# A change to a kernel

A Trainium2 kernel in Tile. Each change is traced through the code before it is run; then its result is given, and at the end why.

## The inputs

From the reference program:

~~~python
kernel_name = 'mk_hybrid_d1_jaxref_r4_5aaeb0'
~~~

The reference program's inputs, by name, type and shape:

~~~text
L0_attn_a_x: float32 [2, 2048, 256]
L0_attn_a_w_in: float32 [768, 256]
L0_attn_a_b_in: float32 [768]
L0_attn_a_w_out: float32 [256, 256]
L0_attn_a_b_out: float32 [256]
L0_attn_b_Wq: float32 [256, 256]
L0_attn_b_bq: float32 [256]
L0_attn_b_Wk: float32 [256, 256]
L0_attn_b_bk: float32 [256]
L0_attn_b_Wv: float32 [256, 256]
L0_attn_b_bv: float32 [256]
L0_attn_b_temperature: float32 [16, 1, 1]
L0_ffn_W_fc: float32 [1024, 256]
L0_ffn_W_proj: float32 [256, 1024]
~~~

## The kernel

This version passes the check below.

~~~python
from contextlib import ExitStack
import concourse.bass as bass
import concourse.tile as tile
from concourse import mybir
from concourse.masks import make_identity
from concourse._compat import with_exitstack
F32 = mybir.dt.float32
BF16 = mybir.dt.bfloat16
AF = mybir.ActivationFunctionType
ALU = mybir.AluOpType
AX = mybir.AxisListType
PSUM = bass.MemoryType.PSUM
DRAM = bass.MemoryType.DRAM
P = 128
NB = 2
T = 2048
D = 256
H = 16
DH = 16
F = 1024
GB = 4
EPS = 1e-5
GROUPS = [(0, 0, 4), (0, 4, 4), (0, 8, 4), (0, 12, 4), (1, 0, 4), (1, 4, 4), (1, 8, 4), (1, 12, 2), (1, 14, 2)]
PREP = [(b, t, 4) for b in range(NB) for t in range(0, T // P, 4)]
PR, PM, PO = 3, 1, 1
SB = 6
GAP = 2
RATIO = 0.55
RATES = (1.7, 3.8), (2.2, 4.8)
LOG = 1
AHEAD = 300
@with_exitstack
def hybrid_kernel(ctx: ExitStack, tc: tile.TileContext, x, wq, wk, wv, bq, bk, bv, wo, bo,
                  Wq, bq2, Wk, bk2, Wv, bv2, temp, wfc, wproj, out):
    nc = tc.nc
    V, S, G, PE = nc.vector, nc.scalar, nc.gpsimd, nc.tensor
    cp = ctx.enter_context(tc.tile_pool(name="const", bufs=1))
    sp = ctx.enter_context(tc.tile_pool(name="s", bufs=1))
    gp = ctx.enter_context(tc.tile_pool(name="g", bufs=1))
    dp = ctx.enter_context(tc.tile_pool(name="d", bufs=1, space=DRAM))
    pr = ctx.enter_context(tc.tile_pool(name="pr", bufs=PR, space=PSUM))
    pm = ctx.enter_context(tc.tile_pool(name="pm", bufs=PM, space=PSUM))
    po = ctx.enter_context(tc.tile_pool(name="po", bufs=PO, space=PSUM))
    ident = cp.tile([P, P], F32, name="ident")
    make_identity(nc, ident)
    mhalf = cp.tile([P, GB], F32, name="mhalf")
    G.memset(mhalf, -0.5)
    def add(out, a, b):
        G.tensor_tensor(out, a, b, ALU.add)
    def wload(w, n, name, eng=nc.sync):
        k = w.shape[0] // P
        t = cp.tile([P, k, n], F32, name=name)
        eng.dma_start(t, w.rearrange("(k p) n -> p k n", p=P))
        return t
    def colbias(b, name):
        t = cp.tile([P, 2], F32, name=name)
        nc.sync.dma_start(t, b.rearrange("(m p) -> p m", p=P))
        return t
    def rowbias(bs, name):
        t = cp.tile([P, len(bs) * D], F32, name=name)
        for i, b in enumerate(bs):
            nc.sync.dma_start(t[:, i * D:(i + 1) * D], b.partition_broadcast(P))
        return t
    xf = x.rearrange("b t d -> (b t) d")
    of = out.rearrange("b t d -> (b t) d")
    x0 = [sp.tile([P, 2, GB, D], F32, tag="s", bufs=SB, name=f"x0_{i}") for i in range(2)]
    for gl in range(4):
        (nc.sync, S)[gl % 2].dma_start(x0[gl // 2][:, gl % 2], xf[gl * 512:(gl + 1) * 512, :].rearrange(
            "(t p) d -> p t d", p=P))
    wk_s, wq_s = wload(wk, D, "wk_s"), wload(wq, D, "wq_s")
    bk_s, bq_s = colbias(bk, "bk_s"), colbias(bq, "bq_s")
    wv_s = wload(wv, D, "wv_s", S)
    bv_s = rowbias([bv], "bv_s")
    wo_s = wload(wo, D, "wo_s", S)
    bo_s = rowbias([bo], "bo_s")
    wfc_s = wload(wfc, F, "wfc_s", S)
    wproj_s = wload(wproj, D, "wproj_s", S)
    wkv_s = cp.tile([P, 2, 2 * D], F32, name="wkv_s")
    S.dma_start(wkv_s[:, :, 0:D], Wk.rearrange("(k p) n -> p k n", p=P))
    S.dma_start(wkv_s[:, :, D:2 * D], Wv.rearrange("(k p) n -> p k n", p=P))
    wq2_s = wload(Wq, D, "wq2_s", S)
    bkv_s = rowbias([bk2, bv2], "bkv_s")
    bq2_s = colbias(bq2, "bq2_s")
    ntemp = cp.tile([P, H], F32, name="ntemp")
    nc.sync.dma_start(ntemp, temp.rearrange("h a b -> (h a b)").partition_broadcast(P))
    G.tensor_scalar(ntemp, ntemp, -1.0, 1.0, ALU.mult, ALU.mult)
    qk_d = [dp.tile([2, H, 3, DH, T], BF16, name=f"qk_d{b}") for b in range(NB)]
    v_d = dp.tile([NB * T, D], F32, name="v_d")
    def norm(X, xh, nb, nm):
        st = gp.tile([P, GB, 6], F32, tag="st", bufs=2, name=f"st_{nm}")
        mv = gp.tile([P, GB, 2], F32, tag="mv", bufs=2, name=f"mv_{nm}")
        rs = gp.tile([P, 2, GB], F32, tag="rs", bufs=2, name=f"rs_{nm}")
        for t in range(nb):
            V.bn_stats(st[:, t, :], X[:, t, :])
        for t in range(nb):
            V.bn_aggr(mv[:, t, :], st[:, t, :])
        G.tensor_scalar(rs[:, 0, 0:nb], mv[:, 0:nb, 1], EPS, 1.0, ALU.add, ALU.mult)
        G.tensor_tensor(rs[:, 1, 0:nb], rs[:, 0, 0:nb], mhalf[:, 0:nb], ALU.pow)
        G.tensor_scalar(rs[:, 0, 0:nb], mv[:, 0:nb, 0], -1.0, 1.0, ALU.mult, ALU.mult)
        for t in range(nb):
            vec().tensor_scalar(xh[:, t, :], X[:, t, :], rs[:, 0, t:t + 1], rs[:, 1, t:t + 1], ALU.add, ALU.mult)
    def psum(nm):
        return pm.tile([P, 512], F32, tag="pm", name=f"ps_{nm}")
    def transposed(xh, xT, nb, nm):
        for c in range(2):
            ps = psum(f"t{nm}_{c}")
            for t in range(nb):
                PE.transpose(ps[:, t * P:(t + 1) * P], xh[:, t, c * P:(c + 1) * P], ident)
            S.copy(xT[:, c, 0:nb * P], ps[:, 0:nb * P])
            yield .11 * nb, 0
    def new_xT(nm):
        return gp.tile([P, 2, GB * P], F32, tag="xT", bufs=2, name=f"xT_{nm}")
    def split(src, nm, eng):
        parts = gp.tile([P, 3, 512], BF16, tag="parts", bufs=2, name=f"parts_{nm}")
        rem = gp.tile([P, 512], F32, tag="rem", bufs=1, name=f"rem_{nm}")
        eng.tensor_scalar(parts[:, 0, :], src, 1.0, 1.0, ALU.mult, ALU.mult)
        eng.tensor_tensor(rem, src, parts[:, 0, :], ALU.subtract)
        eng.tensor_scalar(parts[:, 1, :], rem, 1.0, 1.0, ALU.mult, ALU.mult)
        eng.tensor_tensor(parts[:, 2, :], rem, parts[:, 1, :], ALU.subtract)
        return parts
    def rows_of(dram, b, t0, nb):
        r = (b * T // P + t0) * P
        return dram[r:r + nb * P, :].rearrange("(t p) d -> p t d", p=P)
    def proj_qk(b, t0, i, m, xT, eng, pool=psum):
        w, bb = ((wk_s, bk_s), (wq_s, bq_s))[i]
        nm = f"qk{b}_{t0}_{m}_{i}"
        ps = pool(nm)
        for c in range(2):
            PE.matmul(ps[:, 0:512], w[:, c, m * P:(m + 1) * P], xT[:, c, :], start=(c == 0), stop=(c == 1))
        qf = gp.tile([P, 512], F32, tag="qf", bufs=2, name=f"qf_{nm}")
        S.activation(qf, ps[:, 0:512], AF.Identity, bias=bb[:, m:m + 1])
        parts = split(qf, nm, eng)
        for r in range(3):
            nc.sync.dma_start(qk_d[b][i, m * 8:(m + 1) * 8, r, :, t0 * P:t0 * P + 512], parts[:, r, :])
    def proj_v(b, t0, t2, xT):
        ps = psum(f"v{b}_{t0}_{t2}")
        for t in range(2):
            tt = t2 * 2 + t
            for c in range(2):
                PE.matmul(ps[:, t * D:(t + 1) * D], xT[:, c, tt * P:(tt + 1) * P], wv_s[:, c, :],
                          start=(c == 0), stop=(c == 1))
        vs = gp.tile([P, 2, D], F32, tag="qf", bufs=2, name=f"vs_{b}_{t0}_{t2}")
        S.copy(vs.rearrange("p t d -> p (t d)"), ps)
        for t in range(2):
            add(vs[:, t, :], vs[:, t, :], bv_s)
        nc.sync.dma_start(rows_of(v_d, b, t0 + 2 * t2, 2), vs)
    def prep_a(b, t0):
        nm = f"a{b}_{t0}"
        X = gp.tile([P, GB, D], F32, tag="xa", bufs=2, name=f"xa_{nm}")
        nc.sync.dma_start(X, rows_of(xf, b, t0, 4))
        norm(X, X, 4, nm)
        yield 0, 3.7
        xT = new_xT(nm)
        yield from transposed(X, xT, 4, nm)
        for i in range(2):
            for m in range(2):
                proj_qk(b, t0, i, m, xT, G)
                yield 1.7, 3.6
        for t2 in range(2):
            proj_v(b, t0, t2, xT)
            yield 1.7, 1.4
    def rest_a(xT0):
        for t0 in range(0, 16, 4):
            proj_qk(0, t0, 0, 1, xT0[:, t0 // 2:t0 // 2 + 2, :], G)
            yield 1.7, 3.6
        for t0 in range(0, 16, 4):
            for m in range(2):
                if (t0, m) != (0, 0):
                    proj_qk(0, t0, 1, m, xT0[:, t0 // 2:t0 // 2 + 2, :], G)
                    yield 1.7, 3.6
        for t0 in range(0, 16, 4):
            for t2 in range(2):
                proj_v(0, t0, t2, xT0[:, t0 // 2:t0 // 2 + 2, :])
                yield 1.7, 1.4
    def row(lhsT, rhs, scale, ma, nm):
        s_ = sp.tile([P, T], F32, tag="s", bufs=SB, name=f"s_{nm}")
        for hf in range(2):
            ps = pr.tile([P, 1024], F32, tag="pr", name=f"psr_{nm}_{hf}")
            for c in range(2):
                at[0] = PE.matmul(ps[:, c * 512:(c + 1) * 512], lhsT,
                                  rhs[:, hf * 1024 + c * 512:hf * 1024 + (c + 1) * 512], start=True, stop=True)
            V.tensor_scalar(s_[:, hf * 1024:(hf + 1) * 1024], ps, scale, None, ALU.mult, ALU.min,
                            accum_out=ma[:, hf:hf + 1])
        return s_
    def row_pair(rows, scale, nm):
        ma = sp.tile([P, 2, 2], F32, tag="ma", bufs=4, name=f"ma_{nm}")
        mn = sp.tile([P, 2], F32, tag="mn", bufs=4, name=f"mn_{nm}")
        s2 = [row(rows[r][0], rows[r][1], scale, ma[:, r, :], f"{nm}_{r}") for r in range(2)]
        V.tensor_tensor(mn, ma[:, :, 0], ma[:, :, 1], ALU.min)
        for r in range(2):
            S.activation(s2[r], s2[r], AF.Exp, bias=mn[:, r:r + 1], scale=-1.0, accum_out=rows[r][2])
        return s2
    def load_rep_inner(dst, src):
        nc.sync.dma_start(dst[0:48], src)
        nc.sync.dma_start(dst[48:96], src)
        nc.sync.dma_start(dst[96:128], src[0:32])
    def load_rep_outer(dst, src):
        for i, p in enumerate((0, 0, 0, 1, 1, 1, 2, 2)):
            nc.sync.dma_start(dst[i * 16:(i + 1) * 16], src[p * 16:(p + 1) * 16])
    def attn_a(g):
        b, t0, nb = GROUPS[g]
        R = gp.tile([P, GB, H], F32, tag="R", bufs=3, name=f"R_{g}")
        st[g] = R
        rows = []
        for h in range(H):
            kst = sp.tile([P, T], BF16, tag="stk", bufs=6, name=f"kst_{g}_{h}")
            load_rep_inner(kst, qk_d[b][0, h].rearrange("r d t -> (r d) t"))
            qst = sp.tile([P, 512], BF16, tag="qst", bufs=3, name=f"qst_{g}_{h}")
            load_rep_outer(qst[:, 0:nb * P],
                           qk_d[b][1, h].rearrange("r d t -> (r d) t")[:, t0 * P:(t0 + nb) * P])
            for t in range(nb):
                rows.append((qst[:, t * P:(t + 1) * P], kst, R[:, t, h:h + 1]))
                if len(rows) == 2:
                    row_pair(rows, -0.25, f"a{g}_{h}_{t}")
                    rows = []
                    yield
    def post_a(g):
        b, t0, nb = GROUPS[g]
        R = st[g]
        ri = gp.tile([P, GB, H], F32, tag="ri", bufs=2, name=f"ri_{g}")
        V.reciprocal(ri[:, 0:nb], R[:, 0:nb])
        vec().tensor_tensor(ri[:, 0:nb], ri[:, 0:nb], R[:, 0:nb], ALU.mult)
        o = gp.tile([P, GB, D], F32, tag="xa", bufs=2, name=f"o_{g}")
        nc.sync.dma_start(o[:, 0:nb], rows_of(v_d, b, t0, nb))
        xr = gp.tile([P, GB, D], F32, tag="xr", bufs=4, name=f"xr_{g}")
        st[g] = xr
        nc.sync.dma_start(xr[:, 0:nb], rows_of(xf, b, t0, nb))
        for t in range(nb):
            ov = o[:, t, :].rearrange("p (h d) -> p h d", d=DH)
            vec().tensor_tensor(ov, ov, ri[:, t, :].unsqueeze(2).to_broadcast([P, H, DH]), ALU.mult)
        yield 0, .7 * nb
        oT = new_xT(f"o{g}")
        yield from transposed(o, oT, nb, f"o{g}")
        for t2 in range(nb // 2):
            ps = psum(f"o{g}_{t2}")
            for t in range(2):
                tt = t2 * 2 + t
                for c in range(2):
                    PE.matmul(ps[:, t * D:(t + 1) * D], oT[:, c, tt * P:(tt + 1) * P], wo_s[:, c, :],
                              start=(c == 0), stop=(c == 1))
            os_ = gp.tile([P, 2, D], F32, tag="qf", bufs=2, name=f"os_{g}_{t2}")
            S.copy(os_.rearrange("p t d -> p (t d)"), ps)
            for t in range(2):
                add(os_[:, t, :], os_[:, t, :], bo_s)
            xv = xr[:, t2 * 2:t2 * 2 + 2, :]
            add(xv, xv, os_)
            yield 1.7, 2.5
    def ffn(g, k):
        nb = GROUPS[g][2]
        nm = f"{k}_{g}"
        w = nb * P
        xr = st[g]
        xh = gp.tile([P, GB, D], F32, tag="xh", bufs=1, name=f"xh_{nm}")
        norm(xr, xh, nb, f"f{nm}")
        yield 0, 1.5 + .54 * nb
        xT = new_xT(f"f{nm}")
        yield from transposed(xh, xT, nb, f"f{nm}")
        h = gp.tile([P, F // P, 512], F32, tag="h", bufs=1, name=f"h_{nm}")
        for f in range(F // P):
            ps = psum(f"h{nm}_{f}")
            for c in range(2):
                PE.matmul(ps[:, 0:w], wfc_s[:, c, f * P:(f + 1) * P], xT[:, c, 0:w], start=(c == 0), stop=(c == 1))
            rl = gp.tile([P, 512], F32, tag="rl", bufs=2, name=f"rl_{nm}_{f}")
            S.activation(rl[:, 0:w], ps[:, 0:w], AF.Relu)
            vec().tensor_tensor(h[:, f, 0:w], rl[:, 0:w], rl[:, 0:w], ALU.mult)
            yield .43 * nb, .31 * nb
        for t2 in range(nb // 2):
            ps = psum(f"y{nm}_{t2}")
            for t in range(2):
                tt = t2 * 2 + t
                for f in range(F // P):
                    PE.matmul(ps[:, t * D:(t + 1) * D], h[:, f, tt * P:(tt + 1) * P], wproj_s[:, f, :],
                              start=(f == 0), stop=(f == F // P - 1))
                    if f % 4 == 3 and (t, f) != (1, F // P - 1):
                        yield 1.7, 0, True
            y = gp.tile([P, 512], F32, tag="y", bufs=2, name=f"y_{nm}_{t2}")
            S.copy(y, ps)
            acc = gp.tile([P, 512], F32, tag="acc", bufs=1, name=f"acc_{nm}_{t2}")
            mem = gp.tile([P, 512], F32, tag="mem", bufs=1, name=f"mem_{nm}_{t2}")
            spk = gp.tile([P, 512], F32, tag="spk", bufs=1, name=f"spk_{nm}_{t2}")
            vec().tensor_scalar(acc, y, 1.0, None, ALU.is_gt)
            yield 1.7, 1.5
            for k in range(4):
                e = vec()
                e.tensor_scalar(mem, y if k == 0 else mem, 0.9, 1.0, ALU.mult, ALU.mult)
                e.tensor_tensor(mem, mem, y, ALU.add)
                e.tensor_tensor(mem, mem, acc if k == 0 else spk, ALU.subtract)
                e.tensor_scalar(spk, mem, 1.0, None, ALU.is_gt)
                e.tensor_tensor(acc, acc, spk, ALU.add)
                yield 0, 5.5
            vec().tensor_scalar(acc, acc, 0.2, 1.0, ALU.mult, ALU.mult)
            xv = xr[:, t2 * 2:t2 * 2 + 2, :].rearrange("p t d -> p (t d)")
            add(xv, xv, acc)
            yield 0, 1.7
    def prep_b(g):
        nb = GROUPS[g][2]
        xr = st[g]
        xh = gp.tile([P, GB, D], F32, tag="xh", bufs=1, name=f"xhb_{g}")
        norm(xr, xh, nb, f"b{g}")
        yield 0, 1.5 + .54 * nb
        xT = new_xT(f"b{g}")
        yield from transposed(xh, xT, nb, f"b{g}")
        qT = gp.tile([P, 2, 512], F32, tag="qT", bufs=2, name=f"qT_{g}")
        kv_d = []
        for t in range(nb):
            nm = f"b{g}_{t}"
            ps = psum(f"kv{nm}")
            for c in range(2):
                PE.matmul(ps, xT[:, c, t * P:(t + 1) * P], wkv_s[:, c, :], start=(c == 0), stop=(c == 1))
            kv = gp.tile([P, 512], F32, tag="qf", bufs=2, name=f"kv_{nm}")
            S.copy(kv, ps)
            add(kv, kv, bkv_s)
            parts = split(kv, nm, vec())
            kd = dp.tile([2, 3, P, D], BF16, tag="kvd", bufs=12, name=f"kvd_{nm}")
            for i in range(2):
                nc.sync.dma_start(kd[i].rearrange("r p d -> p r d"), parts[:, :, i * D:(i + 1) * D])
            kv_d.append(kd)
            yield 1.7, 4.7
        for m in range(2):
            ps = psum(f"q2{g}_{m}")
            for c in range(2):
                PE.matmul(ps[:, 0:nb * P], wq2_s[:, c, m * P:(m + 1) * P], xT[:, c, 0:nb * P],
                          start=(c == 0), stop=(c == 1))
            S.activation(qT[:, m, 0:nb * P], ps[:, 0:nb * P], AF.Identity, bias=bq2_s[:, m:m + 1])
            yield .43 * nb, 0
        sb[g] = kv_d, qT
    def attn_b(g):
        b, t0, nb = GROUPS[g]
        kv_d, qT = sb[g]
        xr = st[g]
        for t in range(nb):
            hd = t0 + t
            kst = sp.tile([P, T], BF16, tag="stk", bufs=6, name=f"kb_{g}_{t}")
            vst = sp.tile([P, T], BF16, tag="stk", bufs=6, name=f"vb_{g}_{t}")
            rows = kv_d[t].rearrange("i r (d j) c -> i (r d) (j c)", d=DH)
            load_rep_outer(kst, rows[0])
            load_rep_inner(vst, rows[1])
            acc = po.tile([P, 512], F32, tag="po", name=f"po_{g}_{t}")
            rr = sp.tile([P, 2 * 8], F32, tag="rr", bufs=2, name=f"rr_{g}_{t}")
            ri = sp.tile([P, 2 * 8], F32, tag="rri", bufs=2, name=f"rri_{g}_{t}")
            qb = qT[:, :, t * P:(t + 1) * P].rearrange("p m (d j) -> p m d j", j=8)
            def outs(j, e2):
                nm = f"b{g}_{t}_{j}"
                qs = sp.tile([P, 2, 2, DH], F32, tag="qs", bufs=3, name=f"qs_{nm}")
                with tc.high_priority(AHEAD):
                    V.reciprocal(ri[:, 2 * j:2 * j + 2], rr[:, 2 * j:2 * j + 2])
                    G.tensor_tensor(qs, qb[:, :, :, j].unsqueeze(2).to_broadcast([P, 2, 2, DH]),
                                    ri[:, 2 * j:2 * j + 2].unsqueeze(2).unsqueeze(3).to_broadcast([P, 2, 2, DH]),
                                    ALU.mult)
                for r in range(2):
                    w = qs[:, r].rearrange("p u d -> p (u d)")
                    for c in range(4):
                        PE.matmul(acc[32 * c:32 * (c + 1), :], w, e2[r][:, c * 512:(c + 1) * 512],
                                  start=(j == 0 and r == 0), stop=(j == 7 and r == 1))
            def last():
                ob = gp.tile([P, 512], F32, tag="ob", bufs=2, name=f"ob_{g}_{t}")
                S.copy(ob, acc)
                od = dp.tile([DH, T], F32, tag="od", bufs=4, name=f"od_{g}_{t}")
                for c in range(4):
                    nc.sync.dma_start(od[:, c * 512:(c + 1) * 512], ob[32 * c:32 * c + DH, :])
                ot = gp.tile([P, D], F32, tag="ot", bufs=2, name=f"ot_{g}_{t}")
                nc.sync.dma_start(ot, od.rearrange("d (j c) -> (d j) c", c=D))
                add(xr[:, t, :], xr[:, t, :], ot)
            held = []
            for j in range(8):
                e2 = row_pair([(kst[:, (2 * j + r) * P:(2 * j + r + 1) * P], vst, rr[:, 2 * j + r:2 * j + r + 1])
                               for r in range(2)], ntemp[:, hd:hd + 1], f"b{g}_{t}_{j}")
                held.append((j, e2))
                if j > 0:
                    outs(*held.pop(0))
                if j == 7:
                    outs(*held.pop(0))
                    last()
                yield
    def store(g):
        b, t0, nb = GROUPS[g]
        nc.sync.dma_start(rows_of(of, b, t0, nb), st[g][:, 0:nb])
        yield 0, 0
    st, sb, at = {}, {}, [None]
    hot = [True]
    def vec():
        return V if hot[0] else G
    def add(out, a, b):
        vec().tensor_tensor(out, a, b, ALU.add)
    xT0 = gp.tile([P, F // P, 512], F32, tag="h", bufs=1, name="xT0")
    def wide(nm):
        return pr.tile([P, 1024], F32, tag="pr", name=f"ps_{nm}")
    for gl in range(4):
        X = x0[gl // 2][:, gl % 2]
        hot[0] = False
        norm(X, X, 4, f"a0_{gl}")
        hot[0] = True
        ps = wide(f"t0_{gl}")
        for c in range(2):
            for t in range(4):
                PE.transpose(ps[:, c * 512 + t * P:c * 512 + (t + 1) * P], X[:, t, c * P:(c + 1) * P], ident)
        S.copy(xT0[:, 2 * gl:2 * gl + 2, :].rearrange("p c t -> p (c t)"), ps)
        for i in range(2 if gl == 0 else 1):
            proj_qk(0, 4 * gl, i, 0, xT0[:, 2 * gl:2 * gl + 2, :], V, wide)
    hot[0] = False
    class Lane:
        def __init__(self):
            self.jobs, self.held = [], False
        def ready(self):
            return bool(self.jobs) and self.jobs[0].ready()
        def step(self):
            job = self.jobs[0]
            cost = job.step()
            self.held = bool(cost) and len(cost) > 2
            if cost is None:
                self.jobs.pop(0)
            return cost or (0, 0)
    feeding = [None]
    class Job:
        def __init__(self, *stages, done=None):
            self.stages, self.done, self.wait = list(stages), done, 0
        def ready(self):
            if self.wait > now[0]:
                return False
            return not self.stages or not self.stages[0][1] or feeding[0] in (None, self)
        def step(self):
            if not self.stages:
                if self.done:
                    self.done()
                return None
            gen, feed = self.stages[0]
            if feed:
                feeding[0] = self
            cost = next(gen, None)
            if cost is None:
                self.stages.pop(0)
                self.wait = now[0] + GAP
                if feed:
                    feeding[0] = None
                return 0, 0
            return cost
    now = [0]
    main, side = Lane(), Lane()
    ready_b = {}
    side.jobs.append(Job((rest_a(xT0), True)))
    for b, t0, _ in PREP[4:]:
        side.jobs.append(Job((prep_a(b, t0), False)))
    def stage2(g):
        def done():
            ready_b[g] = now[0] + GAP
        return Job((post_a(g), False), (ffn(g, 1), True), (prep_b(g), False), done=done)
    def work(budget):
        while (main.jobs or side.jobs) and min(budget) > 0:
            lane = main if main.held else side if side.held else main if main.ready() else side
            if not (lane.held or lane.ready()):
                return
            if at[0] is not None:
                with tc.issue_after(at[0].ins):
                    cost = lane.step()
            else:
                cost = lane.step()
            budget[0] -= cost[0]
            budget[1] -= cost[1]
    n = len(GROUPS)
    a_g = b_g = 0
    gen_a = gen_b = None
    budget = [0, 0]
    credit = 0
    while b_g < n:
        if gen_b is None and ready_b.get(b_g, 1 << 30) <= now[0]:
            gen_b = attn_b(b_g)
        if gen_a is None and a_g < n:
            gen_a = attn_a(a_g)
        if gen_a is not None and gen_b is not None:
            credit += RATIO
            pick_b = credit >= 1
            credit -= pick_b
        else:
            pick_b = gen_b is not None
        now[0] += 1
        if pick_b:
            if next(gen_b, 0) == 0:
                gen_b = None
                side.jobs.append(Job((ffn(b_g, 2), True), (store(b_g), False)))
                b_g += 1
                continue
        elif gen_a is not None:
            if next(gen_a, 0) == 0:
                gen_a = None
                main.jobs.append(stage2(a_g))
                a_g += 1
                continue
        rate = RATES[0] if a_g < n else RATES[1]
        for i in range(2):
            budget[i] = min(budget[i] + rate[i], 2 * rate[i])
        if LOG:
            print(now[0], "B" if pick_b else "A" if gen_a else "-", a_g, b_g, len(main.jobs), len(side.jobs), [round(x, 1) for x in budget])
        work(budget)
    hot[0] = True
    while main.jobs or side.jobs:
        now[0] += GAP
        work([1e9, 1e9])
_INS = ["x", "wq", "wk", "wv", "bq", "bk", "bv", "wo", "bo", "Wq", "bq2", "Wk", "bk2", "Wv", "bv2", "temp",
        "wfc", "wproj"]
def kernel(L0_attn_a_x, L0_attn_a_w_in, L0_attn_a_b_in, L0_attn_a_w_out, L0_attn_a_b_out, L0_attn_b_Wq,
           L0_attn_b_bq, L0_attn_b_Wk, L0_attn_b_bk, L0_attn_b_Wv, L0_attn_b_bv, L0_attn_b_temperature,
           L0_ffn_W_fc, L0_ffn_W_proj):
    import numpy as np
    import concourse.bacc as bacc
    from concourse.bass_utils import run_bass_kernel_spmd
    w = np.asarray(L0_attn_a_w_in).reshape(H, 3, DH, D)
    b = np.asarray(L0_attn_a_b_in).reshape(H, 3, DH)
    arrays = {
        "x": L0_attn_a_x,
        "wq": w[:, 0].reshape(D, D).T, "wk": w[:, 1].reshape(D, D).T, "wv": w[:, 2].reshape(D, D).T,
        "bq": b[:, 0].reshape(D), "bk": b[:, 1].reshape(D), "bv": b[:, 2].reshape(D),
        "wo": np.asarray(L0_attn_a_w_out).T, "bo": L0_attn_a_b_out,
        "Wq": L0_attn_b_Wq, "bq2": L0_attn_b_bq, "Wk": L0_attn_b_Wk, "bk2": L0_attn_b_bk,
        "Wv": L0_attn_b_Wv, "bv2": L0_attn_b_bv, "temp": L0_attn_b_temperature,
        "wfc": np.asarray(L0_ffn_W_fc).T, "wproj": np.asarray(L0_ffn_W_proj).T,
    }
    nc = bacc.Bacc("TRN2", target_bir_lowering=False, num_devices=1)
    ins, args = {}, []
    for name in _INS:
        a = np.ascontiguousarray(arrays[name])
        ins[f"in_{name}"] = a
        args.append(nc.dram_tensor(f"in_{name}", a.shape, mybir.dt.from_np(a.dtype), kind="ExternalInput").ap())
    args.append(nc.dram_tensor("out_0", (NB, T, D), F32, kind="ExternalOutput").ap())
    with tile.TileContext(nc, schedule_with_timeline_sim=True) as tc:
        hybrid_kernel(tc, *args)
    r = run_bass_kernel_spmd(nc, [ins], core_ids=[0])
    return r.results[0]["out_0"]
~~~

## The check

Each version is built for the chip and then run in the instruction-level simulator with its race detector on. The run must end, and the outputs must be finite and agree with the reference within bounds. A version can fail by a data race, a semaphore race, a deadlock, NaN or inf, wrong values, a read of memory that it has not written, or a refusal by the build. The simulator fills memory that was never written with NaN and refuses most reads of bytes that still belong to an earlier tile. Tile gives a tile its slot at its first write; tiles of one tag take their slots in the order in which the code first writes them, while other ready work may be reordered; a deadlock over slots is found when the kernel is built. The race detector takes semaphore waits and drains, with what follows from them, as order. Queue order serves between TensorE's matmuls and transposes, except in the row-tile case below; on another engine it does not order a compute instruction's write after an earlier compute instruction's read, whatever the distance. It also counts as data races, when nothing orders them, two engines on one PSUM bank and 32-partition quadrant, reads included; two matmuls from different row tiles of one tiling mode into one bank and quadrant; and two Pool instructions in which different Q7 cores both read or both write the same 16 partitions, the cores being counted from each operand's start partition. A wait on an engine's compute instruction covers its earlier compute instructions. Most reads of SBUF or PSUM bytes last written under another tensor's name are refused, padding included.

## Change 1, to the kernel above

~~~diff
--- before.py
+++ after.py
@@ -23,11 +23,13 @@
 GROUPS = [(0, 0, 4), (0, 4, 4), (0, 8, 4), (0, 12, 4), (1, 0, 4), (1, 4, 4), (1, 8, 4), (1, 12, 2), (1, 14, 2)]
 PREP = [(b, t, 4) for b in range(NB) for t in range(0, T // P, 4)]
 PR, PM, PO = 3, 1, 1
-SB = 6
+SB, XR, STK = 7, 3, 6
 GAP = 2
 RATIO = 0.55
 RATES = (1.7, 3.8), (2.2, 4.8)
-LOG = 1
+CAP = 0.5
+LATE = 4, 6
+LOG = 0
 AHEAD = 300
 @with_exitstack
 def hybrid_kernel(ctx: ExitStack, tc: tile.TileContext, x, wq, wk, wv, bq, bk, bv, wo, bo,
@@ -127,11 +129,14 @@
         ps = pool(nm)
         for c in range(2):
             PE.matmul(ps[:, 0:512], w[:, c, m * P:(m + 1) * P], xT[:, c, :], start=(c == 0), stop=(c == 1))
+            if c == 0:
+                yield .86, 0, True
         qf = gp.tile([P, 512], F32, tag="qf", bufs=2, name=f"qf_{nm}")
         S.activation(qf, ps[:, 0:512], AF.Identity, bias=bb[:, m:m + 1])
         parts = split(qf, nm, eng)
         for r in range(3):
             nc.sync.dma_start(qk_d[b][i, m * 8:(m + 1) * 8, r, :, t0 * P:t0 * P + 512], parts[:, r, :])
+        yield .86, 3.6
     def proj_v(b, t0, t2, xT):
         ps = psum(f"v{b}_{t0}_{t2}")
         for t in range(2):
@@ -139,11 +144,14 @@
             for c in range(2):
                 PE.matmul(ps[:, t * D:(t + 1) * D], xT[:, c, tt * P:(tt + 1) * P], wv_s[:, c, :],
                           start=(c == 0), stop=(c == 1))
+            if t == 0:
+                yield .86, 0, True
         vs = gp.tile([P, 2, D], F32, tag="qf", bufs=2, name=f"vs_{b}_{t0}_{t2}")
         S.copy(vs.rearrange("p t d -> p (t d)"), ps)
         for t in range(2):
             add(vs[:, t, :], vs[:, t, :], bv_s)
         nc.sync.dma_start(rows_of(v_d, b, t0 + 2 * t2, 2), vs)
+        yield .86, 1.4
     def prep_a(b, t0):
         nm = f"a{b}_{t0}"
         X = gp.tile([P, GB, D], F32, tag="xa", bufs=2, name=f"xa_{nm}")
@@ -154,42 +162,40 @@
         yield from transposed(X, xT, 4, nm)
         for i in range(2):
             for m in range(2):
-                proj_qk(b, t0, i, m, xT, G)
-                yield 1.7, 3.6
+                yield from proj_qk(b, t0, i, m, xT, G)
         for t2 in range(2):
-            proj_v(b, t0, t2, xT)
-            yield 1.7, 1.4
+            yield from proj_v(b, t0, t2, xT)
     def rest_a(xT0):
         for t0 in range(0, 16, 4):
-            proj_qk(0, t0, 0, 1, xT0[:, t0 // 2:t0 // 2 + 2, :], G)
-            yield 1.7, 3.6
+            yield from proj_qk(0, t0, 0, 1, xT0[:, t0 // 2:t0 // 2 + 2, :], G)
         for t0 in range(0, 16, 4):
             for m in range(2):
                 if (t0, m) != (0, 0):
-                    proj_qk(0, t0, 1, m, xT0[:, t0 // 2:t0 // 2 + 2, :], G)
-                    yield 1.7, 3.6
+                    yield from proj_qk(0, t0, 1, m, xT0[:, t0 // 2:t0 // 2 + 2, :], G)
         for t0 in range(0, 16, 4):
             for t2 in range(2):
-                proj_v(0, t0, t2, xT0[:, t0 // 2:t0 // 2 + 2, :])
-                yield 1.7, 1.4
-    def row(lhsT, rhs, scale, ma, nm):
-        s_ = sp.tile([P, T], F32, tag="s", bufs=SB, name=f"s_{nm}")
-        for hf in range(2):
-            ps = pr.tile([P, 1024], F32, tag="pr", name=f"psr_{nm}_{hf}")
-            for c in range(2):
-                at[0] = PE.matmul(ps[:, c * 512:(c + 1) * 512], lhsT,
-                                  rhs[:, hf * 1024 + c * 512:hf * 1024 + (c + 1) * 512], start=True, stop=True)
-            V.tensor_scalar(s_[:, hf * 1024:(hf + 1) * 1024], ps, scale, None, ALU.mult, ALU.min,
-                            accum_out=ma[:, hf:hf + 1])
-        return s_
-    def row_pair(rows, scale, nm):
+                yield from proj_v(0, t0, t2, xT0[:, t0 // 2:t0 // 2 + 2, :])
+    def row_pair(rows, scale, nm, out=None):
         ma = sp.tile([P, 2, 2], F32, tag="ma", bufs=4, name=f"ma_{nm}")
         mn = sp.tile([P, 2], F32, tag="mn", bufs=4, name=f"mn_{nm}")
-        s2 = [row(rows[r][0], rows[r][1], scale, ma[:, r, :], f"{nm}_{r}") for r in range(2)]
-        V.tensor_tensor(mn, ma[:, :, 0], ma[:, :, 1], ALU.min)
-        for r in range(2):
-            S.activation(s2[r], s2[r], AF.Exp, bias=mn[:, r:r + 1], scale=-1.0, accum_out=rows[r][2])
-        return s2
+        s2 = []
+        for r, (lhsT, rhs, _) in enumerate(rows):
+            s_ = sp.tile([P, T], F32, tag="s", bufs=SB, name=f"s_{nm}_{r}")
+            s2.append(s_)
+            for hf in range(2):
+                ps = pr.tile([P, 1024], F32, tag="pr", name=f"psr_{nm}_{r}_{hf}")
+                for c in range(2):
+                    at[0] = PE.matmul(ps[:, c * 512:(c + 1) * 512], lhsT,
+                                      rhs[:, hf * 1024 + c * 512:hf * 1024 + (c + 1) * 512], start=True, stop=True)
+                V.tensor_scalar(s_[:, hf * 1024:(hf + 1) * 1024], ps, scale, None, ALU.mult, ALU.min,
+                                accum_out=ma[:, r, hf:hf + 1])
+                if (r, hf) == (1, 1):
+                    V.tensor_tensor(mn, ma[:, :, 0], ma[:, :, 1], ALU.min)
+                    for i in range(2):
+                        S.activation(s2[i], s2[i], AF.Exp, bias=mn[:, i:i + 1], scale=-1.0, accum_out=rows[i][2])
+                    if out:
+                        out(s2)
+                yield
     def load_rep_inner(dst, src):
         nc.sync.dma_start(dst[0:48], src)
         nc.sync.dma_start(dst[48:96], src)
@@ -203,7 +209,7 @@
         st[g] = R
         rows = []
         for h in range(H):
-            kst = sp.tile([P, T], BF16, tag="stk", bufs=6, name=f"kst_{g}_{h}")
+            kst = sp.tile([P, T], BF16, tag="stk", bufs=STK, name=f"kst_{g}_{h}")
             load_rep_inner(kst, qk_d[b][0, h].rearrange("r d t -> (r d) t"))
             qst = sp.tile([P, 512], BF16, tag="qst", bufs=3, name=f"qst_{g}_{h}")
             load_rep_outer(qst[:, 0:nb * P],
@@ -211,9 +217,8 @@
             for t in range(nb):
                 rows.append((qst[:, t * P:(t + 1) * P], kst, R[:, t, h:h + 1]))
                 if len(rows) == 2:
-                    row_pair(rows, -0.25, f"a{g}_{h}_{t}")
+                    yield from row_pair(rows, -0.25, f"a{g}_{h}_{t}")
                     rows = []
-                    yield
     def post_a(g):
         b, t0, nb = GROUPS[g]
         R = st[g]
@@ -222,7 +227,7 @@
         vec().tensor_tensor(ri[:, 0:nb], ri[:, 0:nb], R[:, 0:nb], ALU.mult)
         o = gp.tile([P, GB, D], F32, tag="xa", bufs=2, name=f"o_{g}")
         nc.sync.dma_start(o[:, 0:nb], rows_of(v_d, b, t0, nb))
-        xr = gp.tile([P, GB, D], F32, tag="xr", bufs=4, name=f"xr_{g}")
+        xr = gp.tile([P, GB, D], F32, tag="xr", bufs=XR, name=f"xr_{g}")
         st[g] = xr
         nc.sync.dma_start(xr[:, 0:nb], rows_of(xf, b, t0, nb))
         for t in range(nb):
@@ -238,19 +243,21 @@
                 for c in range(2):
                     PE.matmul(ps[:, t * D:(t + 1) * D], oT[:, c, tt * P:(tt + 1) * P], wo_s[:, c, :],
                               start=(c == 0), stop=(c == 1))
+                if t == 0:
+                    yield .86, 0, True
             os_ = gp.tile([P, 2, D], F32, tag="qf", bufs=2, name=f"os_{g}_{t2}")
             S.copy(os_.rearrange("p t d -> p (t d)"), ps)
             for t in range(2):
                 add(os_[:, t, :], os_[:, t, :], bo_s)
             xv = xr[:, t2 * 2:t2 * 2 + 2, :]
             add(xv, xv, os_)
-            yield 1.7, 2.5
+            yield .86, 2.5
     def ffn(g, k):
         nb = GROUPS[g][2]
         nm = f"{k}_{g}"
         w = nb * P
         xr = st[g]
-        xh = gp.tile([P, GB, D], F32, tag="xh", bufs=1, name=f"xh_{nm}")
+        xh = gp.tile([P, GB, D], F32, tag="xa", bufs=2, name=f"xh_{nm}")
         norm(xr, xh, nb, f"f{nm}")
         yield 0, 1.5 + .54 * nb
         xT = new_xT(f"f{nm}")
@@ -260,10 +267,12 @@
             ps = psum(f"h{nm}_{f}")
             for c in range(2):
                 PE.matmul(ps[:, 0:w], wfc_s[:, c, f * P:(f + 1) * P], xT[:, c, 0:w], start=(c == 0), stop=(c == 1))
+                if c == 0:
+                    yield .215 * nb, 0, True
             rl = gp.tile([P, 512], F32, tag="rl", bufs=2, name=f"rl_{nm}_{f}")
             S.activation(rl[:, 0:w], ps[:, 0:w], AF.Relu)
             vec().tensor_tensor(h[:, f, 0:w], rl[:, 0:w], rl[:, 0:w], ALU.mult)
-            yield .43 * nb, .31 * nb
+            yield .215 * nb, .31 * nb
         for t2 in range(nb // 2):
             ps = psum(f"y{nm}_{t2}")
             for t in range(2):
@@ -271,15 +280,15 @@
                 for f in range(F // P):
                     PE.matmul(ps[:, t * D:(t + 1) * D], h[:, f, tt * P:(tt + 1) * P], wproj_s[:, f, :],
                               start=(f == 0), stop=(f == F // P - 1))
-                    if f % 4 == 3 and (t, f) != (1, F // P - 1):
-                        yield 1.7, 0, True
+                    if f % 2 == 1 and (t, f) != (1, F // P - 1):
+                        yield .86, 0, True
             y = gp.tile([P, 512], F32, tag="y", bufs=2, name=f"y_{nm}_{t2}")
             S.copy(y, ps)
             acc = gp.tile([P, 512], F32, tag="acc", bufs=1, name=f"acc_{nm}_{t2}")
             mem = gp.tile([P, 512], F32, tag="mem", bufs=1, name=f"mem_{nm}_{t2}")
             spk = gp.tile([P, 512], F32, tag="spk", bufs=1, name=f"spk_{nm}_{t2}")
             vec().tensor_scalar(acc, y, 1.0, None, ALU.is_gt)
-            yield 1.7, 1.5
+            yield .86, 1.5
             for k in range(4):
                 e = vec()
                 e.tensor_scalar(mem, y if k == 0 else mem, 0.9, 1.0, ALU.mult, ALU.mult)
@@ -295,7 +304,7 @@
     def prep_b(g):
         nb = GROUPS[g][2]
         xr = st[g]
-        xh = gp.tile([P, GB, D], F32, tag="xh", bufs=1, name=f"xhb_{g}")
+        xh = gp.tile([P, GB, D], F32, tag="xa", bufs=2, name=f"xhb_{g}")
         norm(xr, xh, nb, f"b{g}")
         yield 0, 1.5 + .54 * nb
         xT = new_xT(f"b{g}")
@@ -307,6 +316,8 @@
             ps = psum(f"kv{nm}")
             for c in range(2):
                 PE.matmul(ps, xT[:, c, t * P:(t + 1) * P], wkv_s[:, c, :], start=(c == 0), stop=(c == 1))
+                if c == 0:
+                    yield .86, 0, True
             kv = gp.tile([P, 512], F32, tag="qf", bufs=2, name=f"kv_{nm}")
             S.copy(kv, ps)
             add(kv, kv, bkv_s)
@@ -315,14 +326,16 @@
             for i in range(2):
                 nc.sync.dma_start(kd[i].rearrange("r p d -> p r d"), parts[:, :, i * D:(i + 1) * D])
             kv_d.append(kd)
-            yield 1.7, 4.7
+            yield .86, 4.7
         for m in range(2):
             ps = psum(f"q2{g}_{m}")
             for c in range(2):
                 PE.matmul(ps[:, 0:nb * P], wq2_s[:, c, m * P:(m + 1) * P], xT[:, c, 0:nb * P],
                           start=(c == 0), stop=(c == 1))
+                if c == 0:
+                    yield .215 * nb, 0, True
             S.activation(qT[:, m, 0:nb * P], ps[:, 0:nb * P], AF.Identity, bias=bq2_s[:, m:m + 1])
-            yield .43 * nb, 0
+            yield .215 * nb, 0
         sb[g] = kv_d, qT
     def attn_b(g):
         b, t0, nb = GROUPS[g]
@@ -330,8 +343,8 @@
         xr = st[g]
         for t in range(nb):
             hd = t0 + t
-            kst = sp.tile([P, T], BF16, tag="stk", bufs=6, name=f"kb_{g}_{t}")
-            vst = sp.tile([P, T], BF16, tag="stk", bufs=6, name=f"vb_{g}_{t}")
+            kst = sp.tile([P, T], BF16, tag="stk", bufs=STK, name=f"kb_{g}_{t}")
+            vst = sp.tile([P, T], BF16, tag="stk", bufs=STK, name=f"vb_{g}_{t}")
             rows = kv_d[t].rearrange("i r (d j) c -> i (r d) (j c)", d=DH)
             load_rep_outer(kst, rows[0])
             load_rep_inner(vst, rows[1])
@@ -342,18 +355,23 @@
             def outs(j, e2):
                 nm = f"b{g}_{t}_{j}"
                 qs = sp.tile([P, 2, 2, DH], F32, tag="qs", bufs=3, name=f"qs_{nm}")
-                with tc.high_priority(AHEAD):
+                def scaled():
                     V.reciprocal(ri[:, 2 * j:2 * j + 2], rr[:, 2 * j:2 * j + 2])
                     G.tensor_tensor(qs, qb[:, :, :, j].unsqueeze(2).to_broadcast([P, 2, 2, DH]),
                                     ri[:, 2 * j:2 * j + 2].unsqueeze(2).unsqueeze(3).to_broadcast([P, 2, 2, DH]),
                                     ALU.mult)
-                for r in range(2):
+                def product(r):
                     w = qs[:, r].rearrange("p u d -> p (u d)")
                     for c in range(4):
                         PE.matmul(acc[32 * c:32 * (c + 1), :], w, e2[r][:, c * 512:(c + 1) * 512],
                                   start=(j == 0 and r == 0), stop=(j == 7 and r == 1))
+                later(LATE[0], scaled)
+                later(LATE[1], lambda: product(0))
+                later(LATE[1] + 1, lambda: product(1))
+                if j == 7:
+                    later(LATE[1] + 2, last)
             def last():
-                ob = gp.tile([P, 512], F32, tag="ob", bufs=2, name=f"ob_{g}_{t}")
+                ob = gp.tile([P, 512], F32, tag="ob", bufs=1, name=f"ob_{g}_{t}")
                 S.copy(ob, acc)
                 od = dp.tile([DH, T], F32, tag="od", bufs=4, name=f"od_{g}_{t}")
                 for c in range(4):
@@ -361,17 +379,13 @@
                 ot = gp.tile([P, D], F32, tag="ot", bufs=2, name=f"ot_{g}_{t}")
                 nc.sync.dma_start(ot, od.rearrange("d (j c) -> (d j) c", c=D))
                 add(xr[:, t, :], xr[:, t, :], ot)
-            held = []
+                left[g] -= 1
+                if not left[g]:
+                    side.jobs.append(Job((ffn(g, 2), True), (store(g), False)))
             for j in range(8):
-                e2 = row_pair([(kst[:, (2 * j + r) * P:(2 * j + r + 1) * P], vst, rr[:, 2 * j + r:2 * j + r + 1])
-                               for r in range(2)], ntemp[:, hd:hd + 1], f"b{g}_{t}_{j}")
-                held.append((j, e2))
-                if j > 0:
-                    outs(*held.pop(0))
-                if j == 7:
-                    outs(*held.pop(0))
-                    last()
-                yield
+                yield from row_pair([(kst[:, (2 * j + r) * P:(2 * j + r + 1) * P], vst,
+                                      rr[:, 2 * j + r:2 * j + r + 1]) for r in range(2)], ntemp[:, hd:hd + 1],
+                                    f"b{g}_{t}_{j}", lambda e2, j=j: outs(j, e2))
     def store(g):
         b, t0, nb = GROUPS[g]
         nc.sync.dma_start(rows_of(of, b, t0, nb), st[g][:, 0:nb])
@@ -396,7 +410,8 @@
                 PE.transpose(ps[:, c * 512 + t * P:c * 512 + (t + 1) * P], X[:, t, c * P:(c + 1) * P], ident)
         S.copy(xT0[:, 2 * gl:2 * gl + 2, :].rearrange("p c t -> p (c t)"), ps)
         for i in range(2 if gl == 0 else 1):
-            proj_qk(0, 4 * gl, i, 0, xT0[:, 2 * gl:2 * gl + 2, :], V, wide)
+            for _ in proj_qk(0, 4 * gl, i, 0, xT0[:, 2 * gl:2 * gl + 2, :], V, wide):
+                pass
     hot[0] = False
     class Lane:
         def __init__(self):
@@ -457,40 +472,52 @@
             budget[0] -= cost[0]
             budget[1] -= cost[1]
     n = len(GROUPS)
+    left = [nb for _, _, nb in GROUPS]
+    due = []
+    def later(k, f):
+        due.append((half[0] + k, f))
+    def flush(until):
+        for e in sorted((e for e in due if e[0] <= until), key=lambda e: e[0]):
+            due.remove(e)
+            e[1]()
+    half = [0]
     a_g = b_g = 0
-    gen_a = gen_b = None
+    gen_a = gen_b = gen = None
     budget = [0, 0]
     credit = 0
     while b_g < n:
-        if gen_b is None and ready_b.get(b_g, 1 << 30) <= now[0]:
-            gen_b = attn_b(b_g)
-        if gen_a is None and a_g < n:
-            gen_a = attn_a(a_g)
-        if gen_a is not None and gen_b is not None:
-            credit += RATIO
-            pick_b = credit >= 1
-            credit -= pick_b
-        else:
-            pick_b = gen_b is not None
-        now[0] += 1
-        if pick_b:
-            if next(gen_b, 0) == 0:
+        if half[0] % 4 == 0:
+            if gen_b is None and ready_b.get(b_g, 1 << 30) <= now[0]:
+                gen_b = attn_b(b_g)
+            if gen_a is None and a_g < n:
+                gen_a = attn_a(a_g)
+            if gen_a is not None and gen_b is not None:
+                credit += RATIO
+                gen = gen_b if credit >= 1 else gen_a
+                credit -= credit >= 1
+            else:
+                gen = gen_b or gen_a
+        if gen is not None and next(gen, 0) == 0:
+            if gen is gen_b:
                 gen_b = None
-                side.jobs.append(Job((ffn(b_g, 2), True), (store(b_g), False)))
                 b_g += 1
-                continue
-        elif gen_a is not None:
-            if next(gen_a, 0) == 0:
+            else:
                 gen_a = None
                 main.jobs.append(stage2(a_g))
                 a_g += 1
-                continue
+            continue
+        half[0] += 1
+        now[0] = half[0] // 4
+        flush(half[0])
         rate = RATES[0] if a_g < n else RATES[1]
         for i in range(2):
-            budget[i] = min(budget[i] + rate[i], 2 * rate[i])
+            budget[i] = min(budget[i] + rate[i] / 4, rate[i] * CAP)
         if LOG:
-            print(now[0], "B" if pick_b else "A" if gen_a else "-", a_g, b_g, len(main.jobs), len(side.jobs), [round(x, 1) for x in budget])
+            print(now[0], half[0], "B" if gen is gen_b else "A" if gen_a else "-", a_g, b_g, len(main.jobs), len(side.jobs), [round(x, 1) for x in budget])
         work(budget)
+    while due:
+        half[0] += 1
+        flush(half[0])
     hot[0] = True
     while main.jobs or side.jobs:
         now[0] += GAP
~~~

### Trace

1. Hunks in order.
 - Constants: SB 6 to 7, XR=3, STK=6, CAP, LATE=(4, 6), LOG 0.
 - `proj_qk`, `proj_v`, `post_a`, `ffn` and `prep_b` become finer generators with held yields (tag pm, one slot).
 - `row` merges into `row_pair`, which yields four times and calls `out(s2)` before its fourth yield (tags s, pr, ma, mn).
 - Tag xr goes from 4 to 3 slots, xh moves into tag xa (2), ob goes from 2 to 1.
 - `outs` in `attn_b` now defers `scaled`, `product(0)`, `product(1)` and `last` through `later`. The priority block around the reciprocal goes.
 - `last` counts `left[g]` down and queues `ffn(g, 2)`.
 - The driver counts half steps, picks a generator when `half[0] % 4 == 0`, and flushes `due`.

2. Space. Tag s grows by one [128, 2048] F32 slot, 8 KiB per partition. xr gives back 4 KiB, xh 4 KiB and ob 2 KiB. The net is 2 KiB less, so SBUF space is no concern.

3. Can pm, with one slot, be interleaved across lanes? `yield .86, 0, True` sets `self.held`, and `work` takes `main if main.held else side if side.held`. The half-filled bank is therefore finished by its own lane before another pm tile is begun. The flushed functions touch po, not pm. The initial calls drain `proj_qk` with `for _ in ...: pass`. This closes on the `held` line.

4. Does xa with two slots block? Each lane has at most one xa tile alive in the trace, from its first write to the transposes in `transposed`. Two lanes and two slots fit. xT counts the same way, and `h` is guarded by `feeding`.

5. Are qk_d and v_d written before they are read? Head 8 of `attn_a(0)` is reached at pair 16. By then `rest_a` must have traced four K projections and one Q projection, about 8.6 of the PE budget at 1.7 per tick, or some 5 ticks. All of `rest_a` is near 33 PE units, about 21 ticks, against 32 ticks for the group. The batch 1 preparations have until group 4. This closes by the counts.

6. xr_3 is written after `attn_a(3)`, near tick 185 at a 45% share. Store 0 follows group 0's `attn_b`, which ends near tick 140, and then `ffn(0, 2)`, which is queued in the side lane. No deadlock is likely, since by these ticks `ffn(0, 2)` and `store(0)` are traced before xr_3 is written, and nothing in them uses xr_3.

7. The s tiles. A pair finished at half H has its products at H+6 and H+7. Later pairs first write s at H+1, H+3, H+5 and H+7. Seven slots hold those tiles until the products are traced, so this place is in order.

8. The deferred functions. In `attn_b`, `acc`, `rr`, `ri`, `qb` and `t` are rebound on every trip of `for t in range(nb)`. `scaled` reads `ri`, `rr` and `qb`; `product` writes `acc`; `last` reads `acc` and `t`. Python looks free variables up when the function runs. Only `j`, `e2`, `qs` and `nm` are local to the `outs` call. Before the change all of this ran at once within the same trip. Does the generator move to the next `t` before the flush?

9. Take group g, t=0, j=7. `out(s2)` runs in the fourth `next`, at half H with H % 4 == 3. The entries are due at H+4 (scaled), H+6, H+7 (products) and H+8 (last). The next pick is at half H+1.
 If B is picked there, the first `next(gen_b)` leaves the j loop and executes `acc = po.tile(...)`, `rr = sp.tile(...)`, `ri = ...` and `qb = ...` for t=1. Four nexts later, the flush at H+4 runs `scaled` with j=7.
 It emits `V.reciprocal(ri[:, 14:16], rr[:, 14:16])` on the rr of t=1. So far only columns 0:2 of that rr are written, by the accum_out of j=0. Columns 14:16 get their Exp accumulators only at j=7 of t=1.

10. Can A always intervene? With RATIO 0.55 starting from credit 0, the picks run A B A B A B A B A B B A B A B A B. The eighth B pick is the fifteenth, followed by A and then B. In that case `scaled` is flushed at H+4, during A's slot, with the right rr.
 The seventeenth pick then advances `attn_b` to t=1 at half H+4, before the products at H+6 and H+7. These write the `acc` of t=1 with `start=(j == 0 and r == 0)`, which is False.

11. Followed further, po_0_1 takes the single po slot, and its first write is an accumulating matmul without a start. The Trainium skill's PSUM page states that a matmul without first_mm adds wherever the written bit is set. The bits are set by products j=0..6 of po_0_0, so it adds onto bytes of an earlier tile.
 `last` then runs at H+8 with t=1. It copies the new acc and adds the result into `xr[:, 1]`, so `xr[:, 0]` never receives its attention output. That alone would be wrong values.

12. Is the rr case certain somewhere? Once `a_g` reaches 9, `gen = gen_b or gen_a` always takes B. Group 8 at least has its A finished before its `attn_b` starts, since `stage2(8)` is queued only then. At its step from t=0 to t=1, B follows B, and step 9 applies exactly. Those rr columns hold an earlier rr tile's bytes in a two-slot tag, and nothing has written them under the new name. Only the last t of a group escapes, because the generator then ends without rebinding.

13. Other effects. `last` also repeats names such as ob_0_3; what the builder does with repeated names is not shown. The order of po writes gives no cycle, since the next tile's j=0 products come at H+10, after `last`. No race is evident, since Tile derives the waits from the tiles actually named.

14. Weighing. The late-bound closures break every group with more than one t. The earliest effect is an accumulate onto the previous accumulator's bytes; a reciprocal of unwritten rr columns is certain later. Both are accesses to bytes the tile has not written, and they come before any output comparison. Wrong values rank second, through the misplaced `xr[:, t]`, and NaN third. The forecast is a refused read of unwritten or another tile's data.

Verdict before the run: it reads memory that it has not written, or goes out of bounds (chance of passing: 4 in 100).

### Result

The version read memory that it had not written, or went out of bounds.

~~~text
RuntimeError: Attempt to read data for psum tensor po_0_1_4131 (id: 466) accessed memory that's potentially conflicting with
  - po_0_0_3519 (line 351, id: 392)
~~~

## Trying a fix

Steps 8, 10 and 11 found it. The message's `po_0_1_4131` (id 466) is the rebound `acc` of t=1; line 351 and id 392 belong to `po_0_0_3519`, whose bytes the deferred products add onto. Each deferred function must keep its own trip's `acc`, `rr`, `ri`, `qb` and `t`.

~~~diff
--- before.py
+++ after.py
@@ -353,5 +353,5 @@
             ri = sp.tile([P, 2 * 8], F32, tag="rri", bufs=2, name=f"rri_{g}_{t}")
             qb = qT[:, :, t * P:(t + 1) * P].rearrange("p m (d j) -> p m d j", j=8)
-            def outs(j, e2):
+            def outs(j, e2, acc=acc, rr=rr, ri=ri, qb=qb):
                 nm = f"b{g}_{t}_{j}"
                 qs = sp.tile([P, 2, 2, DH], F32, tag="qs", bufs=3, name=f"qs_{nm}")
@@ -371,5 +371,5 @@
                 if j == 7:
                     later(LATE[1] + 2, last)
-            def last():
+            def last(t=t, acc=acc):
                 ob = gp.tile([P, 512], F32, tag="ob", bufs=1, name=f"ob_{g}_{t}")
                 S.copy(ob, acc)
~~~

Defaults are evaluated in each trip, so `scaled` and `product` see that trip's tiles through `outs`, and `last` keeps its own `t` and `acc`. The old accumulator is copied at H+8, before the next tile's first product at H+10 with a start. No slot or driver count changes. The remaining risk is a fault hidden so far: batch 1 projections or `store(0)` traced too late under the smaller `CAP` and three xr slots. Chance of passing: 80 in 100.

The patched version passed the check.

The run confirms that the patch cures the fault; the patched version was not run on a chip. The defaults of `outs` and `last` keep each trip's tiles and index, the deferral stays whole, and no order is added and nothing given up. The forecast's risk, batch 1 projections or `store(0)` traced too late, did not show in this run. Neither hunk was tested alone.

## Why change 1 failed

Python looks a closure's free variable up when the function runs, so a call deferred past a `yield` sees what the loop has rebound by then. The rule comes from the language.

In the passing kernel these lines stood in closures too, but `outs(*held.pop(0))` and `last()` were called within the same trip.

A chip would be harmed: by the code, j=7's products go to the wrong accumulator and `last` adds to the wrong `xr[:, t, :]`.

The trace in hindsight. The forecast was right. Steps 8, 10 and 11 decided it.

- Step 9, "Four nexts later": `flush` follows the increment, so flush(H+4) comes after three nexts, at H+1, H+2 and H+3.
- Step 9, "So far only columns 0:2 of that rr are written": none are, because the Exp of j=0 comes in the fourth next.
- Step 10, "at half H+4": the pick after A's four steps falls at H+5, still before flush(H+6).
- Step 5, "about 21 ticks": 19 projections at 1.72 make 32.7, and over 1.7 that is about 19.

Step 10's pick order also assumes that no `attn_a` ends on the way; its `continue` would add another 0.55. Step 6's ticks are estimates. The failing run settles the po read; it did not reach the misplaced `xr` add and shows nothing of the rr read. The patched version passed with three xr slots and with the projections in their new interleaving, which bears out the conclusions of steps 5 and 6.

To carry over. When calls inside a Python loop are deferred, check every free variable of the closure for rebinding before the call runs, above all accumulator tiles whose start flag depends on an already captured index.
